# A change to a kernel

A Trainium2 kernel in raw Bass. Each change is traced through the code before it is run; then its result is given, and at the end why.

## The inputs

From the reference program:

~~~python
kernel_name = 'mk_early_fusion_d2_tok_img1024_r4_685913'
~~~

The reference program's inputs, by name, type and shape:

~~~text
x: float32 [16, 3, 96, 96]
txt: float32 [16, 128, 256]
L0_tok_cls_token: float32 [1, 1, 256]
L0_tok_cls_pos_embedding: float32 [1, 1, 256]
L0_tok_ln1_g: float32 [768]
L0_tok_ln1_b: float32 [768]
L0_tok_W: float32 [768, 256]
L0_tok_bias: float32 [256]
L0_tok_ln2_g: float32 [256]
L0_tok_ln2_b: float32 [256]
L0_attn_W_in: float32 [256, 560]
L0_attn_b_in: float32 [560]
L0_attn_A_log: float32 [16]
L0_attn_W_out: float32 [256, 256]
L0_attn_b_out: float32 [256]
L0_ffn_macro_w: float32 [256, 4]
L0_ffn_micro_w: float32 [4, 256, 2]
L0_ffn_gate_w: float32 [8, 256, 512]
L0_ffn_up_w: float32 [8, 256, 512]
L0_ffn_down_w: float32 [8, 512, 256]
L1_attn_Wq: float32 [256, 256]
L1_attn_bq: float32 [256]
L1_attn_Wk: float32 [256, 256]
L1_attn_bk: float32 [256]
L1_attn_Wv: float32 [256, 256]
L1_attn_bv: float32 [256]
L1_attn_Wf: float32 [256, 256]
L1_attn_bf: float32 [256]
L1_ffn_w1: float32 [4, 256, 1024]
L1_ffn_b1: float32 [4, 1024]
L1_ffn_w2: float32 [4, 1024, 256]
L1_ffn_b2: float32 [4, 256]
L1_ffn_wr: float32 [256, 4]
L1_ffn_br: float32 [4]
~~~

## The kernel

This version passes the check below. Parts that the changes do not touch are left out, as marked.

~~~python
from contextlib import ExitStack
import numpy as np
import concourse.bass as bass
from concourse import mybir
F32 = mybir.dt.float32
BF16 = mybir.dt.bfloat16
F16 = mybir.dt.float16
I32 = mybir.dt.int32
U32 = mybir.dt.uint32
ALU = mybir.AluOpType
ACT = mybir.ActivationFunctionType
AX = mybir.AxisListType.X
AXS = [mybir.AxisListType.X, mybir.AxisListType.XY]
P = 128
BATCH, TEXT, D = 16, 128, 256
GRID, PATCH, CH = 6, 16, 3
IMG = GRID * GRID + 1
SEQ = IMG + TEXT
PDIM = PATCH * PATCH * CH
PC = PDIM // P
KC = D // P
PER = 3
IT = -(-BATCH // PER)
IROWS = PER * IMG
IPAD = 112
LAST = BATCH - PER * (IT - 1)
NT = BATCH + IT
PB = IT * PER
NS = 16
SG = 3
SB = PB // SG
EPS = 1e-5
G0, E0, F0 = 4, 2, 512
# ... lines 34 to 38 left out
E1, F1, TOPK = 4, 1024, 2
# ... lines 40 to 46 left out
W1N = KC * F1 + (F1 // P) * D
# ... lines 48 to 53 left out
BACK = (((0, 2, BATCH),), ((1, 3, 1), (BATCH + 1, 1, 1)), ((4, BATCH - 4, 1), (BATCH + 2, IT - 2, 1)))
BESIDE = 2 * P
PADS, PETAB = 4, 5
ACT_ROWS = (6, 12)
# ... lines 58 to 62 left out
XW0 = G0 * E0 * W0N
CW = 1024
# ... lines 65 to 74 stand in the diff
def ceil_even(n):
    return n + n % 2
# ... lines 77 to 94 left out
        self.eng, self.sem, self.n, self.loop = eng, sem, 0, None
    def link(self, ins):
        ins.then_inc(self.sem, 1)
        if self.loop is None:
            self.n += 1
            self.eng.wait_ge(self.sem, self.n)
        else:
            self.loop[1] += 1
            self.eng.wait_ge(self.sem, self.loop[0] * self.loop[2] + (self.n + self.loop[1]))
# ... lines 104 to 124 left out
def batch_cols(view, t, rows):
# ... lines 126 to 128 left out
    part = view[:, :, bass.ds((t - BATCH) * (PER * SEQ), PER * SEQ)]
# ... lines 130 to 134 left out
def build(nc, txt, patches, wtok, cols, rows_a, consts, pe_table, wsmall, w0, wattn, rows_f, w1, wsmall1,
          b2rows, out):
    with ExitStack() as ctx:
        def sb(name, shape, dt=F32):
            return ctx.enter_context(nc.sbuf_tensor(name, shape, dt))
        def sem(name):
            return ctx.enter_context(nc.semaphore(name))
        h = sb("h", [P, NT, D])
        XW, YW = G0 * E0 * W0N, 16800
        X = sb("X", [P, XW])
        Y = sb("Y", [P, YW])
        stage = sb("stage", [P, 2, CW])
# ... lines 147 to 151 left out
        onesf = sb("onesf", [P, P])
        stats = sb("stats", [P, NT, 2, 6])
        mv = sb("mv", [P, NT, 2])
        rs4 = sb("rs4", [P, 4, NT])
        var, std, rstd, newt = (rs4[:, i, :] for i in range(4))
        yv = sb("yv", [P, NT])
        shift = sb("shift", [P, NT])
        groups = sb("groups", [P, SG + 1])
        ra = sb("ra", [P, 12, NT])
        rb = sb("rb", [P, 12, NT])
        rc = sb("rc", [P, 12, NT])
        oh = sb("oh", [P, TOPK, 4, NT])
        ohb = sb("ohb", [P, 4, NT], BF16)
        raf = ra.rearrange("p g t -> p (g t)")
# ... lines 166 to 172 stand in the diff
        minus = rc[:, 2 * TOPK:3 * TOPK, :]
# ... lines 174 to 176 left out
        slote = sb("slote", [P, SLOT1], I32)
        spare = sb("spare", [P, SLOT1])
        slot_at = sb("slot_at", [P, SLOT1])
        nearly = stage[:, 0, :].bitcast(BF16).rearrange("p (c n) -> p c n", n=P)
        PS = ctx.enter_context(nc.psum_tensor("PS", [P, 8, 512], F32))
# ... lines 182 to 185 left out
        source = sb("source", [P, SLOT1], U32)
# ... lines 187 to 268 left out
        w1h = end.take([W1W], F16)
# ... lines 270 to 304 left out
        def w0_high(n):
            return w0x[:, 2 * n * CW:(2 * n + 1) * CW]
        def w0_low(n):
            return w0x[:, (2 * n + 1) * CW:2 * (n + 1) * CW]
        def w0_part(first, n, low):
# ... lines 310 to 317 stand in the diff
        consts_loaded = sem("consts_loaded")
# ... lines 319 to 329 left out
        xni_ready = sem("xni_ready")
        image_tr = sem("image_tr")
# ... lines 332 to 342 stand in the diff
        dve_done = sem("dve_done")
# ... lines 344 to 346 left out
        gram_psum = sem("gram_psum")
# ... lines 348 to 358 left out
        sc_ready = sem("sc_ready")
        y_psum = sem("y_psum")
        z_psum = sem("z_psum")
        g_ready = sem("g_ready")
        o_psum = sem("o_psum")
        h_added = sem("h_added")
# ... lines 365 to 367 left out
        def w1_landed(e):
            return (w1_cast[0], 16) if e == 0 else (w1_cast[1], 16 * (E1 - 1))
# ... lines 370 to 459 left out
        BCD_TEXT = (4, 5, 0, 1, 6, 7)
# ... lines 461 to 467 stand in the diff
            for k in range(4):
# ... lines 469 to 479 left out
        def keep_clock(n, bank):
            for _ in range(n):
                nc.tensor.matmul(PS[:, bank, 0:P], onesb[:, :], onesb[:, :], start=True, stop=True)
# ... lines 483 to 488 left out
        def row_pieces(done):
            first, last = ACT_ROWS[done], (1 + done) * NT
            step = -(-(last - first) // PIECES[done])
            return [(c, min(c + step, last)) for c in range(first, last, step)]
        def act_rows(act, done, inrow):
# ... lines 494 to 499 left out
            nc.scalar.activation(inrow[:, 0:n, :], nearly[:, 0:n, :], ACT.Relu, bias=1.0, scale=-1.0).then_inc(act_hot, 1)
        def pe_slots(pe, done, n, tiles, inrow, intile):
# ... lines 502 to 505 left out
            for i in range(n):
                if i in pieces:
                    pe.wait_ge(hot_ready, earlier + pieces.index(i) + 1)
# ... lines 509 to 561 left out
        def dest_of_token(dve, chain, tiles, from_, to, taken):
            dve.wait_ge(consts_ready, PADS + 3 + SG)
# ... lines 564 to 566 left out
        def positions(dve, chain, choices, tiles, done, inrow, intile, pairs, singles):
# ... lines 568 to 632 left out
            from_, to = (tok[:, i, 0:tiles] for i in (1, 2))
# ... lines 634 to 637 left out
            chain.link(nc.vector.scalar_tensor_tensor(out=from_, in0=tile_, scalar=float(P), in1=from_, op0=ALU.mult,
                                                      op1=ALU.add))
            dest_of_token(dve, chain, tiles, from_, to, taken)
            chain.link(nc.vector.tensor_copy(dest[:, 0:tiles], to))
            dve.sem_inc(dest_ready, 1)
            alone = slice(2 * pairs, 2 * pairs + singles)
            chain.link(nc.vector.tensor_scalar(so[:, 1:4], so[:, 1:4], -1.0, float(last), ALU.mult, ALU.add))
# ... lines 645 to 648 left out
            chain.link(nc.vector.tensor_tensor(sf[:, alone], sf[:, alone], sg_, ALU.min))
            nc.vector.tensor_copy(slote[:, 0:tiles], sf).then_inc(slots_ready, 1)
# ... lines 651 to 671 stand in the diff
            bound(amax[:, 0:1])
            dve.sem_inc(amax_ready, 1)
        def dve_scale(dve, chain, layer):
            dve.wait_ge(amax_psum, layer + 1)
            top, scale_, un = amax[:, 2:3], hscale[:, 2 * layer:2 * layer + 1], hscale[:, 2 * layer + 1:2 * layer + 2]
            chain.link(nc.vector.tensor_reduce(top, PS[:, 5 - layer, 0:P], AX, ALU.max))
# ... lines 678 to 684 stand in the diff
            pe.wait_ge(amax_ready, layer + 1)
            nc.tensor.matmul(PS[:, 5 - layer, 0:P], amax[:, 0:1].broadcast_to([P, P]), k_ident, start=True, stop=True)\
# ... lines 687 to 792 left out
        def h0_parts(i, b):
# ... lines 794 to 797 left out
            s, half = b // 2, b % 2
# ... lines 799 to 801 left out
        def act_experts0(act):
            def split_x(i, slot):
                act.wait_ge(x_tr, i + 1)
                to, from_ = x0_parts(i, xh, slot)
                nc.scalar.activation(to, from_, ACT.Copy).then_inc(x_hi, 1)
            def nonlinear(i, b):
                act.wait_ge(gate_psum, step0(i, b))
                gate, _, to, _, _, _, _ = h0_parts(i, b)
                nc.scalar.activation(to, gate, ACT.Silu).then_inc(act_out, 1)
            def split_h(i, b):
# ... lines 812 to 815 left out
                _, _, _, _, whole, to, _ = h0_parts(i, b)
                nc.scalar.activation(to, whole, ACT.Copy, scale=hscale[:, 0:1]).then_inc(hT_hi, 1)
            def first_y(i, slot, j):
# ... lines 819 to 822 left out
                for a in range(tiles0(i)):
                    nc.scalar.activation(ybuf[:, slot, a, :], PS[:, Y_BANKS[0], a * D:(a + 1) * D], ACT.Copy,
                                         scale=wall[:, bass.ds(first0(i) + a, 1), 0]).then_inc(y_begun, 1)
# ... lines 826 to 855 left out
        def dve_experts0(dve, chain):
            def split_x(i, slot):
                dve.wait_ge(x_hi, i + 1)
                low, from_ = x0_parts(i, xl, slot)
                high, _ = x0_parts(i, xh, slot)
                nc.vector.tensor_tensor(low, from_, high, ALU.subtract).then_inc(x_lo, 1)
# ... lines 862 to 866 left out
            def combine(i, b):
                dve.wait_ge(up_psum, step0(i, b))
                dve.wait_ge(act_out, step0(i, b))
                _, up, gate, whole, _, _, _ = h0_parts(i, b)
                nc.vector.tensor_tensor(whole, up, gate, ALU.mult).then_inc(h_ready, 1)
            def split_h(i, b):
                dve.wait_ge(hT_hi, step0(i, b))
                _, _, _, _, whole, high, low = h0_parts(i, b)
                nc.vector.scalar_tensor_tensor(out=low, in0=whole, scalar=hscale[:, 0:1], in1=high, op0=ALU.mult,
                                               op1=ALU.subtract).then_inc(hT_lo, 1)
            def whole_y(i, slot):
                dve.wait_ge(y_done, i + 1)
                for a in range(tiles0(i)):
                    dve.wait_ge(y_begun, first0(i) + a + 1)
                    part = ybuf[:, slot, a, :].unsqueeze(1)
# ... lines 882 to 1012 left out
        def act_experts1(act):
            def split_x(i, slot):
                act.wait_ge(x1_tr, i + 1)
                to, from_ = x_parts(i, x1h, slot)
                nc.scalar.activation(to, from_, ACT.Copy).then_inc(x1_hi, 1)
# ... lines 1018 to 1029 left out
            def copy_y(i, slot, j):
                for a in range(tiles_of(i)):
# ... lines 1032 to 1034 left out
                    nc.scalar.activation(y1buf[:, slot, a, :], PS[:, 4 + a, 0:D], ACT.Copy,
                                         scale=wall1[:, bass.ds(first_tile(i) + a, 1)]).then_inc(y1_copied, 1)
# ... lines 1037 to 1047 left out
        def dve_experts1(dve, chain):
            def split_x(i, slot, j, e):
                dve.wait_ge(x1_hi, i + 1)
                low, from_ = x_parts(i, x1l, slot)
                high, _ = x_parts(i, x1h, slot)
                nc.vector.tensor_tensor(low, from_, high, ALU.subtract).then_inc(x1_lo, 1)
# ... lines 1054 to 1061 left out
            def split_h(i, s):
# ... lines 1063 to 1069 left out
                nc.vector.scalar_tensor_tensor(out=lo_, in0=act_, scalar=hscale[:, 2:3], in1=hi_, op0=ALU.mult,
                                               op1=ALU.subtract).then_inc(h1_lo, 1)
# ... lines 1072 to 1116 left out
        def sp_rest(sp):
            for t, n in ((0, BATCH), (BATCH, IT)):
                sp.wait_ge(h_added, t + n)
# ... lines 1120 to 1161 left out
        def pe_rest(pe):
            pe_gram(pe)
            pe_count(pe, 0)
            pe.wait_ge(rows_known, 1)
# ... lines 1166 to 1173 stand in the diff
            keep_clock(30, 6)
            pe_experts0(pe)
# ... lines 1176 to 1181 left out
        def dve_rest(dve, chain, scales, newton):
# ... lines 1183 to 1193 left out
            top, score, a, b = rc[:, 8, :], rc[:, 9, :], rc[:, 10, :], rc[:, 11, :]
# ... lines 1195 to 1197 left out
            chain.link(nc.vector.tensor_reduce(score, rb[:, 0:4, :].rearrange("p g t -> p t g"), AX, ALU.max))
# ... lines 1199 to 1202 left out
            micro = rb[:, 4:12, :].rearrange("p (g e) t -> p e g t", e=E0)
            for e in range(E0):
# ... lines 1205 to 1210 left out
            for e in range(E0):
# ... lines 1212 to 1218 stand in the diff
            dve_layer1(dve, chain, newton)
# ... lines 1220 to 1226 left out
        def bias_out(pe, e, parts=range(F1 // P)):
            n = 3 * parts[0]
            for c in parts:
                off = e * W1N + KC * F1 + c * D
                for g_, w_ in ((gbh, w1h), (gbh, w1l), (gbl, w1h)):
                    left = g_[:, e * (F1 // P) + c:e * (F1 // P) + c + 1].broadcast_to([P, P])
                    ins = nc.tensor.matmul(PS[:, C_BANKS[e // 2], (e % 2) * D:(e % 2 + 1) * D], left,
                                           w_[:, off:off + D], start=(n == 0), stop=(n == 3 * (F1 // P) - 1))
                    n += 1
            if e % 2 and n == 3 * (F1 // P):
# ... lines 1237 to 1240 left out
        AGGREGATED = (range(0, 3), range(3, 6), range(6, 9), (*range(9, 11), BATCH, BATCH + 1), (*range(11, 13), BATCH + 2, BATCH + 3))
# ... lines 1242 to 1248 stand in the diff
            def image(n):
# ... lines 1250 to 1260 left out
            def text(b, slot):
# ... lines 1262 to 1299 left out
            def transpose_p(b):
                part = b % PER
# ... lines 1302 to 1306 left out
                nc.tensor.transpose(PS[:, 4, 2 * P:3 * P], pB[:, part, :], k_ident).then_inc(pt_psum, 1)
            def values(b, slot):
                n, part = b // PER, b % PER
# ... lines 1310 to 1316 left out
                if part == PER - 1 or b == BATCH - 1:
                    pe.wait_ge(vi_copied, min(n + 2, IT))
# ... lines 1319 to 1387 left out
        def act_attention(act, roots, normal):
            def image(n):
                act.wait_ge(xi_tr, n + 1)
                nc.scalar.activation(xTi[:, :, n, :], PS[:, IMAGE_BANK[n], 0:KC * P].rearrange("p (k r) -> p k r", k=KC),
                                     ACT.Copy).then_inc(xTi_copied, 1)
            def beside(n):
                nc.scalar.activation(xTi[:, :, n, :], PS[:, 7, BESIDE:BESIDE + KC * P].rearrange("p (k r) -> p k r", k=KC),
                                     ACT.Copy).then_inc(xTi_copied, 1)
            def text(b, slot):
# ... lines 1397 to 1399 left out
                nc.scalar.activation(xTb[:, slot, :, IMG:SEQ], PS[:, 7, 0:KC * P].rearrange("p (k r) -> p k r", k=KC),
                                     ACT.Copy).then_inc(xTb_copied, 1)
            def exps(b):
                act.wait_ge(s_max, b + 1)
                nc.scalar.activation(nmax, smax, ACT.Copy, scale=-SCALE).then_inc(max_negated, 1)
# ... lines 1405 to 1410 left out
            def normalise_p(b, slot):
                act.wait_ge(rsum_ready, b + 1)
                own = pB[0:IMG, b % PER, b % PER * IMG:(b % PER + 1) * IMG]
                nc.scalar.activation(own, own, ACT.Copy, scale=rsum[0:IMG, slot, 1:2]).then_inc(p_normed, 1)
            def copy_pt(b):
                act.wait_ge(pt_psum, b + 1)
                part = b % PER
                to = (part + 1) * IMG
# ... lines 1419 to 1422 left out
            def copy_v(b, slot):
                act.wait_ge(v_psum, b + 1)
                nc.scalar.activation(vb[:, slot, :], PS[:, 2, 0:PAY1], ACT.Copy)
                nc.scalar.activation(base1[:, :, b:b + 1], PS[:, 2, PAY1:PAYV].unsqueeze(2), ACT.Copy).then_inc(v_copied, 1)
            def copy_vi(n):
# ... lines 1428 to 1430 left out
                nc.scalar.activation(base1[0:r, :, t:t + 1], PS[0:r, 5, PAY1:PAYV].unsqueeze(2), ACT.Copy).then_inc(vi_copied, 1)
            def negate(b):
                for n in range(b + 1 if b else 0, min(b + 2, W1W // CW)):
                    act.wait_ge(*w1_landed(n * CW // W1N))
                    nc.scalar.activation(w1l[:, n * CW:(n + 1) * CW], w1h[:, n * CW:(n + 1) * CW], ACT.Copy, scale=-1.0)\
                        .then_inc(w1_negated, 1)
# ... lines 1437 to 1439 left out
            nc.scalar.activation(bT.rearrange("p i k -> p (i k)"), PS[:, 6, 0:2 * KC], ACT.Copy).then_inc(prep_copied, 1)
# ... lines 1441 to 1445 left out
            nc.scalar.activation(sums1[:, 0:E1], PS[:, 6, 8 + KC * E1:8 + (KC + 1) * E1], ACT.Copy).then_inc(prep_copied, 1)
# ... lines 1447 to 1449 left out
            nc.scalar.activation(sums1[:, E1:2 * E1], PS[:, 2, D:PAY1], ACT.Copy).then_inc(prep_copied, 1)
# ... lines 1451 to 1480 left out
        def pool_attention(pool):
# ... lines 1482 to 1498 left out
            def cast(e):
                nc.gpsimd.dma_start(of_expert(w1h, e), of_expert(w1, e)).then_inc(w1_landed(e)[0], 16)
            def add(e):
                pool.wait_ge(w1_negated, (e + 1) * W1N // CW)
                nc.gpsimd.dma_start(of_expert(w1l, e), of_expert(w1, e), accum_op=ALU.add, max_dma_last_dim=4 * CW).then_inc(w1_whole(e)[0], 16)
# ... lines 1504 to 1527 left out
        def dve_attention(dve, chain, newton):
# ... lines 1529 to 1537 left out
            def norm_image(n):
                t = BATCH + n
                nc.vector.tensor_scalar(xnF[:, 2 + n, :], h[:, t, :], mv[:, t, 0:1], rstd[:, t:t + 1],
                                        ALU.subtract, ALU.mult).then_inc(xi_ready, 1)
# ... lines 1542 to 1554 left out
            def maxima(b):
# ... lines 1556 to 1558 left out
                nc.vector.tensor_reduce(smax[0:IMG, 1:2], sB1[0:IMG, :], AX, ALU.max).then_inc(s_max, 1)
# ... lines 1560 to 1576 left out
            nc.vector.tensor_tensor(gbl, gb1, gbh, ALU.subtract).then_inc(gb_split, 1)
# ... lines 1578 to 1596 left out
            def batch(b, slot):
# ... lines 1598 to 1618 left out
                if b == 6:
                    chain.link(nc.vector.tensor_tensor(newt, var, rstd, ALU.mult))
                    chain.link(nc.vector.tensor_tensor(old, over(mv[:, :, 0], E1), over_experts(sums1[:, 0:E1]), ALU.mult))
# ... lines 1622 to 1631 stand in the diff
                chain.link(nc.vector.tensor_tensor(raw1, base1, over(newt, E1), ALU.mult))
                chain.link(nc.vector.tensor_tensor(raw1, raw1, old, ALU.add))
# ... lines 1634 to 1660 left out
        def sp_layer1(sp):
            for t, n in ((0, BATCH), (BATCH, IT)):
                sp.wait_ge(h3_added, ADDED_TEXT[BATCH - 1] if t == 0 else ADDED_IMAGE[IT - 1])
# ... lines 1664 to 1691 left out
        def pe_layer1(pe):
# ... lines 1693 to 1698 left out
            bias_out(pe, 0, range(F1 // P // 2, F1 // P))
# ... lines 1700 to 1709 stand in the diff
            pe.wait_ge(dest_ready, 2)
            pe_scale(pe, 1)
            pe.wait_ge(c_copied, 1)
            keep_clock(45, 3)
# ... lines 1714 to 1716 left out
        def dve_layer1(dve, chain, newton):
# ... lines 1718 to 1722 left out
            def off_mean():
                chain.link(nc.vector.tensor_tensor(l2, over(mv[:, :, 0], E1), over_experts(sums1[:, 0:E1]), ALU.mult))
                chain.link(nc.vector.tensor_tensor(raw1, raw1, l2, ALU.subtract))
# ... lines 1726 to 1730 left out
            first_max(chain, lg, v1, oh[:, 0], rc[:, 0:4, :], rc[:, 4:8, :])
# ... lines 1732 to 1739 stand in the diff
            chain.link(nc.vector.reciprocal(ga, ra[:, 10, :]))
# ... lines 1741 to 1745 left out
            dve.sem_inc(pay_ready, 1)
# ... lines 1747 to 1755 stand in the diff
                chain.link(nc.vector.tensor_tensor(pairs_, rest1[:, 0:2, :], rest1[:, 2:4, :], ALU.add))
                chain.link(nc.vector.tensor_tensor(whole, pairs_[:, 0, :], pairs_[:, 1, :], ALU.add))
                chain.link(nc.vector.tensor_tensor(whole, whole, csum, ALU.add))
                chain.link(nc.vector.tensor_tensor(rest1[:, :, :], whole.unsqueeze(1).broadcast_to([P, E1, D]), rest1[:, :, :],
                                                   ALU.subtract))
# ... lines 1761 to 1763 left out
        def _(sp):
# ... lines 1765 to 1774 left out
            for q in range(2):
# ... lines 1776 to 1785 stand in the diff
        def _(pool):
# ... lines 1787 to 1794 left out
            for g in range(SG):
# ... lines 1796 to 1798 left out
            nc.gpsimd.tensor_scalar(spare[:, :], k_slot, float(P), float(TOKENS), ALU.mult, ALU.add).then_inc(consts_ready, 1)
            nc.gpsimd.tensor_scalar(slot_at[:, :], k_slot, float(P), None, ALU.mult)
            nc.gpsimd.tensor_copy(k_tile[:, NT:TOPK * NT], k_tile[:, 0:NT])
            pool.wait_ge(consts_ready, PADS + 2 + SG)
# ... lines 1803 to 1808 left out
            nc.gpsimd.tensor_tensor(petab[0:IPAD, :], petab[0:IPAD, :], r_b2[0:IPAD, :], ALU.add).then_inc(petab_ready, 1)
# ... lines 1810 to 1838 stand in the diff
            chain = Chain(act, act_done)
# ... lines 1840 to 1844 left out
            def normal(to, from_, t, rows):
                return nc.scalar.activation(to, from_, ACT.Identity, bias=shift[0:rows, t:t + 1], scale=rstd[0:rows, t:t + 1])
# ... lines 1847 to 1851 left out
            def copy_patch(j):
                if j >= 2:
                    act.wait_ge(tok_psum, j - 1)
                for half in range(2):
                    act.wait_ge(patch_tr, 2 * j + half + 1)
# ... lines 1857 to 1882 left out
            def copy_text(i):
                act.wait_ge(text_tr, i + 1)
                src = PS[:, i % 4, :].rearrange("p (b k r) -> p k b r", b=2, k=KC)
                to = xT[:, :, 2 * i * SEQ:2 * (i + 1) * SEQ].rearrange("p k (b s) -> p k b s", s=SEQ)[:, :, :, IMG:SEQ]
                nc.scalar.activation(to, src, ACT.Copy).then_inc(text_copied, 1)
            def move_text(n):
                g, b = n // 2, PER * (n % 2)
                act.wait_ge(bcd_psum, n + 1)
                for to, q in ((sD, 2), (sC, 1)):
                    part = to[32 * g:32 * g + 32, b * SEQ:(b + PER) * SEQ].rearrange("p (b s) -> p b s", s=SEQ)[:, :, IMG:SEQ]
# ... lines 1893 to 1915 left out
            nc.scalar.activation(boutT, PS[:, 6, 0:KC], ACT.Copy).then_inc(prep_copied, 1)
# ... lines 1917 to 1920 left out
            for j in range(IT):
                act.wait_ge(image_tr, j + 1)
                rows_ = tile_rows(BATCH + j)
                src = PS[:, IMAGE_TR[j], 0:KC * P].rearrange("p (k r) -> p k r", k=KC)[:, :, 0:rows_]
                nc.scalar.activation(batch_cols(xT, BATCH + j, rows_), src.rearrange("p k (b s) -> p k b s", s=IMG), ACT.Copy)\
# ... lines 1926 to 1928 left out
            for g in range(SG):
                act.wait_ge(bcd_psum, 6 + g + 1)
                nc.scalar.activation(sD[32 * g:32 * g + 32, :].rearrange("p (b s) -> p b s", s=SEQ)[:, :, 0:IMG],
                                     PS[64:96, BCD_IMAGE[g], 0:SB * IMG].rearrange("p (b s) -> p b s", s=IMG),
# ... lines 1933 to 1935 left out
            chain.link(nc.scalar.activation(sA[0:96, :], sA[0:96, :], ACT.Exp, scale=-1.0))
            nc.scalar.activation(sA[0:96, :], sA[0:96, :], ACT.Ln, bias=1.0).then_inc(sp_ready, 1)
# ... lines 1938 to 1956 stand in the diff
        @block.tensor
        def _(pe):
            def tr_patch(j):
# ... lines 1960 to 1962 left out
                for half in range(2):
                    for c in range(3):
                        ins = nc.tensor.transpose(PS[:, 1 + 2 * (j % 2) + half, c * IPAD:(c + 1) * IPAD],
                                                  pt[0:IPAD, j, (3 * half + c) * P:(3 * half + c + 1) * P],
# ... lines 1967 to 1986 left out
            def tr_text(i):
                pe.wait_ge(xnt_ready, 2 * i + 2)
                if i == 0:
                    pe.wait_ge(patch_copied, IT)
# ... lines 1991 to 2009 left out
            pe.wait_ge(tok_added, IT)
# ... lines 2011 to 2027 left out
            for j in range(IT):
                pe.wait_ge(xni_ready, j + 1)
# ... lines 2030 to 2046 left out
            def prepare_routes():
# ... lines 2048 to 2056 left out
                routes = cst[0:96, 0:96].rearrange("p (g r) -> p g r", g=SG)[:, :, NS:NS + NR]
                tiles_ = PS[:, 6, 0:NT * NR].rearrange("p (t r) -> p t r", r=NR)
                for b in range(SB + 2):
                    if b < SB:
                        to, left = tiles_[:, b:min(NT, b + SB * SG):SB, :], sC[0:96, b * SEQ + IMG:(b + 1) * SEQ]
                    else:
                        j = b - SB
                        to = tiles_[0:IROWS, BATCH + j:NT:2, :]
                        left = cI[0:96, j * IROWS:(j + 1) * IROWS]
                    ins = nc.tensor.matmul(to, left, routes, start=True, stop=True)
                ins.then_inc(prep_psum, 1)
            def scan_sum():
                pe.wait_ge(b_moved, 9)
                pe.wait_ge(d_moved, 9)
# ... lines 2071 to 2077 stand in the diff
            def z_matmul(i):
# ... lines 2079 to 2091 stand in the diff
                            ins = nc.tensor.matmul(out_, wz[:, k, m * P:(m + 1) * P], batch_cols(xT, t, rows_)[:, k],
                                                   start=(k == 0), stop=(k == KC - 1))
                ins.then_inc(z_psum, 1)
            def o_matmul(i):
                pe.wait_ge(g_ready, i + 1)
                if i >= 2:
                    pe.wait_ge(h_added, 2 * (i - 1))
                for a in range(2):
                    rows_ = tile_rows(2 * i + a)
                    if i == 1 and a == 1:
                        pe.wait_ge(base_ready, 2)
                    for k in range(KC):
                        ins = nc.tensor.matmul(PS[0:rows_, O_BANKS[(2 * i + a) % 4], 0:D + NR], gT[:, i % 2, k, a, 0:rows_],
                                               wox[:, k, :], start=(k == 0), stop=(k == KC - 1))
                ins.then_inc(o_psum, 1)
            pe.wait_ge(image_copied, IT)
# ... lines 2108 to 2121 stand in the diff
        @block.vector
        def _(dve):
# ... lines 2124 to 2225 left out
            for j in range(IT):
                t = BATCH + j
                nc.vector.tensor_scalar(xni[:, j, :], h[:, t, :], mv[:, t, 0:1], rstd[:, t:t + 1], ALU.subtract, ALU.mult)\
                    .then_inc(xni_ready, 1)
            for n in range(6):
                g, b = n // 2, PER * (n % 2)
                dve.wait_ge(bcd_psum, n + 1)
                part = sB[32 * g:32 * g + 32, b * SEQ:(b + PER) * SEQ].rearrange("p (b s) -> p b s", s=SEQ)[:, :, IMG:SEQ]
                nc.vector.tensor_scalar(part, PS[0:32, BCD_TEXT[n], 0:PER * TEXT].rearrange("p (b s) -> p b s", s=TEXT),
                                        c_bcd[0:32, :], None, ALU.add).then_inc(b_moved, 1)
            for g in range(SG):
                dve.wait_ge(bcd_psum, 6 + g + 1)
                each = lambda ap: ap.rearrange("p (b s) -> p b s", s=IMG)
                to = sB[32 * g:32 * g + 32, :].rearrange("p (b s) -> p b s", s=SEQ)[:, :, 0:IMG]
                nc.vector.tensor_scalar(to, each(PS[0:32, BCD_IMAGE[g], 0:SB * IMG]), c_bcd[0:32, :], None, ALU.add)
                ins = nc.vector.tensor_scalar(cI[32 * g:32 * g + 32, :], PS[32:64, BCD_IMAGE[g], 0:SB * IMG], c_bcd[32:64, :],
# ... lines 2242 to 2245 left out
            def add_bout(t, n):
                rows_ = h[:, t:t + n, :]
# ... lines 2248 to 2253 stand in the diff
            nc.vector.scalar_tensor_tensor(out=sD[0:96, :], in0=sD[0:96, :], scalar=0.0, in1=sA[0:96, :],
# ... lines 2255 to 2263 left out
            for rows_, t0, t1 in ((P, 0, BATCH), (IROWS, BATCH, NT)):
                ins = nc.vector.tensor_tensor(raw[0:rows_, :, t0:t1], in_bank[0:rows_, :, t0:t1],
                                              over_tiles(std_)[0:rows_, :, t0:t1], ALU.mult)
# ... lines 2267 to 2271 left out
            for lo, hi, at_, cc in ((0, IMG, 0, by_batch(cI, IMG)), (IMG, SEQ, SB * IMG, by_batch(sC, SEQ)[:, :, IMG:SEQ])):
                nc.vector.tensor_tensor(sA[0:96, at_:at_ + SB * (hi - lo)].rearrange("p (b s) -> p b s", b=SB),
# ... lines 2274 to 2279 left out
            nc.vector.tensor_tensor(raw, raw, old, ALU.add).then_inc(base_ready, 1)
# ... lines 2281 to 2288 stand in the diff
                    t = 2 * i + a
                    rows_ = tile_rows(t)
                    from_ = PS[0:rows_, O_BANKS[t % 4], :]
                    nc.vector.scalar_tensor_tensor(out=h[0:rows_, t, :], in0=from_[:, 0:D], scalar=yv[0:rows_, t:t + 1],
                                                   in1=h[0:rows_, t, :], op0=ALU.mult, op1=ALU.add)
                    nc.vector.scalar_tensor_tensor(out=rc[0:rows_, :, t], in0=from_[:, D:D + NR], scalar=yv[0:rows_, t:t + 1],
                                                   in1=rc[0:rows_, :, t], op0=ALU.mult, op1=ALU.add).then_inc(h_added, 1)
                for a in range(2):
                    t = 2 * i + a
                    dve.wait_ge(h_added, t + 1)
                    nc.vector.bn_stats(stats[:, t, 0, :], h[:, t, :]).then_inc(stats_ready, 1)
                if i:
                    dve.wait_ge(stats_ready, 2 * i)
                    for t in (2 * i - 2, 2 * i - 1):
                        ins = nc.vector.bn_aggr(mv[:, t, :], stats[:, t, 0, :])
# ... lines 2304 to 2309 stand in the diff
def position_table():
# ... lines 2311 to 2340 left out
def chunks(w, parts):
# ... lines 2342 to 2350 left out
def lay_out(i):
# ... lines 2352 to 2371 left out
    w0 = np.concatenate([np.concatenate([chunks(f["L0_ffn_gate_w"][e], KC).reshape(P, -1),
# ... lines 2373 to 2409 left out
~~~

## The check

Each version is built for the chip and then run in the instruction-level simulator with its race detector on. The run must end, and the outputs must be finite and agree with the reference within bounds. A version can fail by a data race, a semaphore race, a deadlock, NaN or inf, wrong values, a read of memory that it has not written, or a refusal by the build. The simulator fills memory that was never written with NaN and refuses most reads of bytes that still belong to an earlier tile. The race detector takes semaphore waits and drains, with what follows from them, as order. Queue order serves between TensorE's matmuls and transposes, except in the row-tile case below; on another engine it does not order a compute instruction's write after an earlier compute instruction's read, whatever the distance. It also counts as data races, when nothing orders them, two engines on one PSUM bank and 32-partition quadrant, reads included; two matmuls from different row tiles of one tiling mode into one bank and quadrant; and two Pool instructions in which different Q7 cores both read or both write the same 16 partitions, the cores being counted from each operand's start partition. A wait on an engine's compute instruction covers its earlier compute instructions. Most reads of SBUF or PSUM bytes last written under another tensor's name are refused, padding included.

## Change 1, to the kernel above

~~~diff
--- before.py
+++ after.py
@@ -65,10 +65,11 @@
 SCALE = float(D) ** -0.5
 NATT = 4 * KC * D + 3 * SEQ + P + SEQ
 NSM1 = 4 * KC + (F1 // P) * E1 + E1
-W0C, CAST, ADDED = XW0 // CW, 4, 4
-BY_ACT = range(8, W0C)
-NEGATED = (0, 2, 2, 2, 2, 2, 2, 2, 2, 0, 0)
-GRAM = 256
+W0C, CAST = XW0 // CW, 4
+BY_DVE, BY_ACT = (0, 2, 4), (1, 3, 5)
+BESIDE_GELU = (0, 4, 0, 2, 2, 2, 2)
+BESIDE_SUMS = (2, 2, 2, 2)
+GRAM, ROOT = 256, 64.0
 NR = G0 + G0 * E0
 AHEAD = 2
 SAT = 17.0
@@ -166,7 +167,6 @@
         sm = sb("sm", [P, 32])
         hscale = sb("hscale", [P, 4])
         amax = sb("amax", [P, 4])
-        tops = sb("tops", [P, G0 * E0])
         gates = sb("gates", [P, TOPK, NT])
         posf = sb("posf", [P, TOPK, NT])
         pos = sb("pos", [P, TOPK, NT], I32)
@@ -310,8 +310,6 @@
             return w0x[:, 2 * first * CW:2 * (first + n) * CW].rearrange("p (c h n) -> p c h n", h=2, n=CW)[:, :, low, :]
         def w0_source(first, n):
             return w0[:, first * CW:(first + n) * CW].rearrange("p (c n) -> p c n", n=CW)
-        def w0_rounded(n):
-            return (own_high, n + 1) if n < BY_ACT[0] else (w0_cast[(n - BY_ACT[0]) // CAST], 16)
         def in_w0(off):
             return off // CW * 2 * CW + off % CW
         patches_loaded = [sem(f"patches_loaded{i}") for i in range(3)]
@@ -332,11 +330,9 @@
         image_copied = sem("image_copied")
         b_moved = sem("b_moved")
         d_moved = sem("d_moved")
-        w0_cast = [sem(f"w0_cast{i}") for i in range(len(BY_ACT) // CAST)]
-        own_loaded = [sem(f"own_loaded{i}") for i in range(2)]
-        own_high = sem("own_high")
-        own_split = sem("own_split")
-        w0_negated = sem("w0_negated")
+        w0_cast = [sem(f"w0_cast{i}") for i in range(W0C // CAST)]
+        dve_negated = sem("dve_negated")
+        act_negated = sem("act_negated")
         w0_added = sem("w0_added")
         consts_ready = sem("consts_ready")
         rows_known = sem("rows_known")
@@ -461,7 +457,8 @@
         IMAGE_TR = (2, 3, 4, 5, 2, 3)
         BCD_IMAGE = (0, 1, 6)
         TEXT_NEEDS = [min(BATCH // 2, (PER * n + 2) // 2 + 1) for n in range(6)]
-        Z_BANKS = (2, 3, 1)
+        Z_BANKS = (2, 3, 1, 7, *((2, 3, 1) * 3)[0:NT // 2 - 4])
+        SCAN_AT = 400
         O_BANKS = (4, 5, 0, 6)
         block = ctx.enter_context(nc.Block())
         def summed(eng):
@@ -651,21 +648,23 @@
         def pe_gram(pe):
             for e in range(G0 * E0):
                 for u in range(2):
-                    pe.wait_ge(*w0_rounded(3 * e + u))
+                    pe.wait_ge(w0_cast[(3 * e + u) // CAST], 16)
                     for n in range(KC * F0 // P):
                         part = w0_high(3 * e + u)[:, n * P:(n + 1) * P]
                         ins = nc.tensor.matmul(PS[:, 7, GRAM:GRAM + P], part, part, start=(e == 0 and u == 0 and n == 0),
                                                stop=(e == G0 * E0 - 1 and u == 1 and n == KC * F0 // P - 1))
             ins.then_inc(gram_psum, 1)
-        def dve_gram(dve, chain):
+        def pe_gram1(pe):
+            blocks = [e * W1N + n * P for e in range(E1) for n in range(KC * F1 // P)]
+            for at_ in blocks:
+                part = w1h[:, at_:at_ + P]
+                ins = nc.tensor.matmul(PS[:, 7, GRAM:GRAM + P], part, part, start=(at_ == blocks[0]), stop=(at_ == blocks[-1]))
+            ins.then_inc(gram_psum, 1)
+        def dve_gram(dve, chain, layer):
             squares = rb.rearrange("p g t -> p (g t)")[:, 0:P]
-            dve.wait_ge(gram_psum, 1)
+            dve.wait_ge(gram_psum, layer + 1)
             chain.link(nc.vector.tensor_tensor(squares, PS[:, 7, GRAM:GRAM + P], k_ident, ALU.mult))
             return squares
-        def top_of_half(e, half):
-            at_ = e * W1N + half * CW
-            return nc.vector.tensor_reduce(tops[:, 2 * e + half:2 * e + half + 1], w1h[:, at_:at_ + CW], AX, ALU.max,
-                                           apply_absolute_value=True)
         def dve_bound(dve, chain, weights, bound):
             chain.link(nc.vector.tensor_reduce(amax[:, 0:1], weights, AX, ALU.max,
                                                apply_absolute_value=True))
@@ -678,7 +677,7 @@
             if layer == 0:
                 chain.link(nc.vector.tensor_scalar(un, top, float(D) / 2 ** 16, 1e-20, ALU.mult, ALU.max))
             else:
-                chain.link(nc.vector.tensor_scalar(un, top, 1.0 / 2 ** 15, 1e-20, ALU.mult, ALU.max))
+                chain.link(nc.vector.tensor_scalar(un, top, ROOT / 2, 1.0 / 2 ** 15, ALU.add, ALU.mult))
             chain.link(nc.vector.reciprocal(scale_, un))
             dve.sem_inc(scale_ready, 1)
         def pe_scale(pe, layer):
@@ -1166,8 +1165,7 @@
             keep_clock(32, 4)
             pe_slots(pe, 0, NT, SLOT0, inrow0, intile0)
             keep_clock(45, 4)
-            pe.wait_ge(own_split, BY_ACT[0])
-            pe.wait_ge(w0_added, 16 * len(BY_ACT) // ADDED)
+            pe.wait_ge(w0_added, 16 * W0C // CAST)
             pe.wait_ge(slots_ready, 1)
             pe.wait_ge(dest_ready, 1)
             pe_scale(pe, 0)
@@ -1212,7 +1210,7 @@
                 chain.link(nc.vector.tensor_tensor(pay[:, :, D + e], u[:, e, :], a, ALU.mult))
             dve.sem_inc(pay_ready, 1)
             positions(dve, chain, 1, SLOT0, 0, inrow0, intile0, PAIRS0, SINGLES0)
-            dve_bound(dve, chain, dve_gram(dve, chain), lambda a_: None)
+            dve_bound(dve, chain, dve_gram(dve, chain, 0), lambda a_: None)
             dve_scale(dve, chain, 0)
             dve_experts0(dve, chain)
             dve_attention(dve, chain, newton)
@@ -1242,7 +1240,6 @@
         LAST_STATS = (13, 14, 15, NT - 2, NT - 1)
         IMAGE_BIAS = (1, 2, 3, 7, 8, 9)
         IMAGE_BESIDE = {4: 2, 8: 3, 9: 4, 10: 5}
-        TOPS_IN = (7, 8, 9, 10, 11, 12, 14)
         ADDED_TEXT = [b + 1 + b // PER for b in range(BATCH)]
         ADDED_IMAGE = [(PER + 1) * (n + 1) for n in range(IT - 1)] + [NT]
         def pe_attention(pe):
@@ -1622,10 +1619,6 @@
                     chain.link(nc.vector.tensor_tensor(old, old, over_experts(sums1[:, E1:2 * E1]), ALU.add))
                 if b > 9:
                     moments(AGGREGATED[b - 10])
-                if b in TOPS_IN:
-                    e, half = divmod(TOPS_IN.index(b), 2)
-                    dve.wait_ge(*w1_landed(e))
-                    top_of_half(e, half)
             def logit_base():
                 dve.wait_ge(v_copied, BATCH)
                 dve.wait_ge(vi_copied, IT)
@@ -1700,10 +1693,12 @@
             for e in range(1, E1):
                 pe.wait_ge(*w1_whole(e))
                 bias_out(pe, e)
+            pe.wait_ge(*w1_landed(E1 - 1))
+            pe_gram1(pe)
             pe_count(pe, 1)
             biases_rest()
             pe.wait_ge(rows_known, 2)
-            keep_clock(85, 3)
+            keep_clock(50, 3)
             pe_slots(pe, 1, TOPK * NT, SLOT1, inrow1, intile1)
             keep_clock(40, 3)
             pe.wait_ge(slots_ready, 2)
@@ -1732,8 +1727,6 @@
             chain.link(nc.vector.scalar_tensor_tensor(out=l2, in0=oh[:, 0], scalar=-1e30, in1=lg, op0=ALU.mult, op1=ALU.add))
             first_max(chain, l2, v2, oh[:, 1], rc[:, 0:4, :], rc[:, 4:8, :])
             nc.vector.tensor_tensor(rb[:, 1, :], v2, v1, ALU.subtract).then_inc(logits_ready, 1)
-            dve.wait_ge(*w1_landed(E1 - 1))
-            top_of_half(E1 - 1, 1)
             dve.wait_ge(sig_ready, 2)
             ga, gb_ = gates[:, 0, :], gates[:, 1, :]
             chain.link(nc.vector.tensor_scalar(ra[:, 10, :], rb[:, 0, :], 1.0, None, ALU.add))
@@ -1747,9 +1740,9 @@
             positions(dve, chain, TOPK, SLOT1, 1, inrow1, intile1, PAIRS1, SINGLES1)
             def add_bias(a_):
                 chain.link(nc.vector.tensor_reduce(amax[:, 3:4], c_b1c, AX, ALU.max, apply_absolute_value=True))
-                chain.link(nc.vector.scalar_tensor_tensor(out=a_, in0=a_, scalar=float(D), in1=amax[:, 3:4],
+                chain.link(nc.vector.scalar_tensor_tensor(out=a_, in0=a_, scalar=float(D) / (2 * ROOT), in1=amax[:, 3:4],
                                                           op0=ALU.mult, op1=ALU.add))
-            dve_bound(dve, chain, tops[:, 0:2 * E1], add_bias)
+            dve_bound(dve, chain, dve_gram(dve, chain, 1), add_bias)
             def rest_of_outputs():
                 dve.wait_ge(c_copied, 1)
                 pairs_, whole = y1buf[:, 0], y1buf[:, 1, 0, :]
@@ -1776,10 +1769,6 @@
                 sp.dma_start(h[:, 8 * q:8 * q + 8, :], txt[8 * q:8 * q + 8].rearrange("b s d -> s b d"))\
                     .then_inc(text_loaded[q], 16)
             sp.dma_start(wsm[:, :], wsmall).then_inc(wsm_loaded, 16)
-            for n in range(BY_ACT[0]):
-                if n >= 2:
-                    sp.wait_ge(own_split, n - 1)
-                sp.dma_start(stage[:, n % 2, :], w0[:, n * CW:(n + 1) * CW]).then_inc(own_loaded[n % 2], 16)
             sp_rest(sp)
             store_out(sp)
         @block.gpsimd
@@ -1810,29 +1799,25 @@
             pool.wait_ge(petab_ready, 4)
             nc.gpsimd.tensor_tensor(petab[0:IPAD, :], petab[0:IPAD, :], r_cls[0:IPAD, :], ALU.add).then_inc(petab_ready, 1)
             pool.wait_ge(petab_ready, 5)
+            def cast(g):
+                nc.gpsimd.dma_start(w0_part(CAST * g, CAST, 0), w0_source(CAST * g, CAST)).then_inc(w0_cast[g], 16)
+            cast(0)
             pool.wait_ge(wsm_loaded, 16)
             nc.gpsimd.tensor_copy(wbcd_pad, wr0).then_inc(petab_ready, 1)
             nc.gpsimd.tensor_copy(wox[:, :, 0:D], wout).then_inc(petab_ready, 1)
-            def cast(g):
-                first = BY_ACT[0] + CAST * g
-                nc.gpsimd.dma_start(w0_part(first, CAST, 0), w0_source(first, CAST)).then_inc(w0_cast[g], 16)
-            def add(first):
-                pool.wait_ge(w0_negated, first + ADDED - BY_ACT[0])
-                nc.gpsimd.dma_start(w0_part(first, ADDED, 1), w0_source(first, ADDED), accum_op=ALU.add).then_inc(w0_added, 16)
-            for g in range(len(BY_ACT) // CAST):
-                if BY_ACT[0] + CAST * g == (XW - BATCH * D) // CW:
+            def add(g):
+                if g in BY_DVE:
+                    pool.wait_ge(dve_negated, CAST * (BY_DVE.index(g) + 1))
+                else:
+                    pool.wait_ge(act_negated, CAST * (BY_ACT.index(g) + 1))
+                nc.gpsimd.dma_start(w0_part(CAST * g, CAST, 1), w0_source(CAST * g, CAST), accum_op=ALU.add)\
+                    .then_inc(w0_added, 16)
+            for g in range(1, W0C // CAST):
+                if g == (XW - BATCH * D) // CW // CAST:
                     pool.wait_ge(text_tr, BATCH // 2)
                 cast(g)
-            pool.wait_ge(xni_ready, IT)
-            for n in range(BY_ACT[0]):
-                pool.wait_ge(own_loaded[n % 2], 16 * (n // 2 + 1))
-                nc.gpsimd.tensor_copy(w0_high(n), stage[:, n % 2, :]).then_inc(own_high, 1)
-                pool.wait_ge(own_high, n + 1)
-                nc.gpsimd.tensor_tensor(w0_low(n), stage[:, n % 2, :], w0_high(n), ALU.subtract).then_inc(own_split, 1)
-                if n == BY_ACT[0] - 2:
-                    add(BY_ACT[0])
-            for first in range(BY_ACT[0] + ADDED, W0C, ADDED):
-                add(first)
+            for g in range(W0C // CAST):
+                add(g)
             pool_rest(pool)
         @block.scalar
         def _(act):
@@ -1938,19 +1923,18 @@
             act.wait_ge(delta_ready, 1)
             nc.scalar.activation(sA[0:96, :], sD[0:96, :], ACT.Exp, scale=c_nega).then_inc(decay_ready, 1)
             def negate(n):
-                act.wait_ge(*w0_rounded(n))
-                nc.scalar.activation(w0_low(n), w0_high(n), ACT.Copy, scale=-1.0).then_inc(w0_negated, 1)
-            chunk = BY_ACT[0]
+                act.wait_ge(w0_cast[n // CAST], 16)
+                nc.scalar.activation(w0_low(n), w0_high(n), ACT.Copy, scale=-1.0).then_inc(act_negated, 1)
+            chunks = [CAST * g + n for g in BY_ACT for n in range(CAST)]
             for i in range(NT // 2):
-                for n in range(chunk, chunk + NEGATED[i]):
-                    negate(n)
-                chunk += NEGATED[i]
+                for n in range(BESIDE_GELU[i] if i < len(BESIDE_GELU) else 0):
+                    negate(chunks.pop(0))
                 act.wait_ge(z_psum, i + 1)
                 if i >= 2:
                     act.wait_ge(o_psum, i - 1)
                 for m in range(KC):
                     ins = nc.scalar.activation(gT[:, i % 2, m, :, :],
-                                               PS[:, Z_BANKS[i % 3], :].rearrange("p (t m r) -> p m t r", t=2, m=KC)[:, m],
+                                               PS[:, Z_BANKS[i], :].rearrange("p (t m r) -> p m t r", t=2, m=KC)[:, m],
                                                ACT.Gelu, bias=c_bz[:, m:m + 1])
                 ins.then_inc(g_ready, 1)
             act_rest(act, roots, normal)
@@ -2071,7 +2055,8 @@
                 for b in range(SB + 2):
                     text = b < SB
                     c, n = (SB * IMG + b * TEXT, TEXT) if text else ((b - SB) * IROWS, IROWS)
-                    to = PS[0:n, 7, b:b + SB * SG:SB] if text else PS[0:n, 7, SB * SG + b - SB:SB * SG + IT:2]
+                    at_ = SCAN_AT + b if text else SCAN_AT + SB * SG + b - SB
+                    to = PS[0:n, 6, at_:SCAN_AT + SB * SG + (0 if text else IT):SB if text else 2]
                     pe.wait_ge(sc_ready, 2 if text else 1)
                     ins = nc.tensor.matmul(to, sA[0:96, c:c + n], groups[0:96, 0:SG], start=True, stop=True)
                 ins.then_inc(y_psum, 1)
@@ -2079,13 +2064,13 @@
                 if i == 2:
                     pe.wait_ge(b_moved, 8)
                     pe.wait_ge(d_moved, 8)
-                if i >= 3:
-                    pe.wait_ge(g_ready, i - 2)
+                if i >= 4:
+                    pe.wait_ge(g_ready, i - 3 if i < 7 else i - 2)
                 for a in range(2):
                     t = 2 * i + a
                     rows_ = tile_rows(t)
                     for m in range(KC):
-                        out_ = PS[:, Z_BANKS[i % 3], (a * KC + m) * P:(a * KC + m) * P + rows_]
+                        out_ = PS[:, Z_BANKS[i], (a * KC + m) * P:(a * KC + m) * P + rows_]
                         if rows_ != P:
                             out_ = out_.rearrange("p (b s) -> p b s", s=IMG)
                         for k in range(KC):
@@ -2108,14 +2093,17 @@
             for i in range(3):
                 z_matmul(i)
             prepare_routes()
-            keep_clock(60, 7)
+            z_matmul(3)
+            keep_clock(8, 5)
             pe.wait_ge(base_ready, 1)
             o_matmul(0)
+            z_matmul(4)
             scan_sum()
-            for i in range(3, NT // 2):
+            o_matmul(1)
+            for i in range(5, NT // 2):
                 z_matmul(i)
-                o_matmul(i - 2)
-            for i in range(NT // 2 - 2, NT // 2):
+                o_matmul(i - 3)
+            for i in range(NT // 2 - 3, NT // 2):
                 o_matmul(i)
             pe.sem_inc(xn_tr, AHEAD)
             pe_rest(pe)
@@ -2248,6 +2236,12 @@
                 nc.vector.tensor_tensor(rows_, rows_, r_bout.unsqueeze(1).broadcast_to([P, n, D]), ALU.add)\
                     .then_inc(bout_added, 1)
             dve.wait_ge(xnt_ready, BATCH)
+            chunks = [CAST * g + n for g in BY_DVE for n in range(CAST)]
+            def negate(n):
+                dve.wait_ge(w0_cast[n // CAST], 16)
+                nc.vector.tensor_scalar(w0_low(n), w0_high(n), -1.0, None, ALU.mult).then_inc(dve_negated, 1)
+            for _ in range(CAST):
+                negate(chunks.pop(0))
             add_bout(0, 8)
             add_bout(8, 8)
             dve.wait_ge(sp_ready, 1)
@@ -2281,8 +2275,8 @@
             dve.wait_ge(base_ready, 2)
             dve.wait_ge(bout_added, 2)
             dve.wait_ge(y_psum, 1)
-            nc.vector.tensor_copy(yv[0:IROWS, BATCH:NT], PS[0:IROWS, 7, SB * SG:SB * SG + IT])
-            chain.link(nc.vector.tensor_copy(yv[:, 0:BATCH], PS[:, 7, 0:BATCH]))
+            nc.vector.tensor_copy(yv[0:IROWS, BATCH:NT], PS[0:IROWS, 6, SCAN_AT + SB * SG:SCAN_AT + SB * SG + IT])
+            chain.link(nc.vector.tensor_copy(yv[:, 0:BATCH], PS[:, 6, SCAN_AT:SCAN_AT + BATCH]))
             for i in range(NT // 2):
                 dve.wait_ge(o_psum, i + 1)
                 for a in range(2):
@@ -2304,6 +2298,8 @@
                     chain.link(ins)
                 if i == 1:
                     add_bout(BATCH, IT)
+                for _ in range(BESIDE_SUMS[i] if i < len(BESIDE_SUMS) else 0):
+                    negate(chunks.pop(0))
                 if i == BATCH // 2 - 1:
                     dve.wait_ge(bout_added, 3)
             dve_rest(dve, chain, scales, newton)
~~~

### Trace

**Step 1. Hunks in order.**
- Constants: W0C = 24 chunks (XW0/CW, if W0N is the 3 chunks per expert that `3 * e + u` indicates). CAST is 4. BY_DVE, BESIDE_GELU, BESIDE_SUMS and ROOT appear, and BY_ACT is redefined; ADDED and NEGATED go.
- `tops` and `w0_rounded` are removed. Semaphores own_loaded, own_high, own_split and w0_negated go; dve_negated and act_negated come, and w0_cast has 6 entries.
- Z_BANKS has 11 entries and SCAN_AT is 400.
- pe_gram waits on w0_cast; pe_gram1 is new in bank 7, columns 256:384; dve_gram takes a layer; the layer-1 `un` changes.
- pe_rest waits for w0_added 96. TOPS_IN and top_of_half go. keep_clock 85 becomes 50. add_bias is rescaled.
- SP loses the stage loads. Pool casts six groups, then adds six.
- ACT negates groups 1, 3, 5 between Gelus and reads Z_BANKS[i].
- scan_sum moves from bank 7 to bank 6, columns 400 up; z_matmul waits change; PE order changes.
- DVE negates groups 0, 2, 4 and reads yv from bank 6.

**Step 2. Chunk counts.** BESIDE_GELU sums to 0+4+0+2+2+2+2 = 12, and ACT's list holds 3*4 = 12. DVE pops 4 early, then BESIDE_SUMS gives 8, total 12. Neither list is popped when it is already empty. Pool's add(0) needs dve_negated 4, add(1) act_negated 4, add(2) dve_negated 8, add(5) act_negated 12. Each is reached. w0_added gets 6*16 = 96 = 16*24//4, which closes pe_rest's wait.

**Step 3. Removed waits.** own_split gated SP, PE and nothing else in print; its waits are all gone. pe_gram for e=0..7, u=0..1 touches chunk 3e+u up to 22, group 5 at most, so `w0_cast[(3 * e + u) // CAST]` stays in range. Only one DMA increments each w0_cast, so 16 means landed.

**Step 4. Z banks.** The tuple is (2,3,1,7,2,3,1,2,3,1,2). z4 reuses bank 2 from z0 and waits g_ready 1. z5 waits 2 (bank 3 from z1), z6 waits 3 (bank 1 from z2). z7 reuses bank 2 from z4 and waits 5; z8 waits 6, z9 waits 7, z10 waits 8 (bank 2 from z7). All match the Gelu that freed the bank. z3 in bank 7: BCD_TEXT[5] = 7 was read by the sixth text moves, and z2 already waited b_moved 8 and d_moved 8. That is closed by those waits.

**Step 5. Deadlock in the new order?** PE: z0 z1 z2, routes, z3, o0, z4, scan, o1, z5, o2, z6, o3, z7, o4, z8 and so on. ACT's Gelu i needs z_psum i+1 and o_psum i-1. z6 needs g_ready 3, so Gelu 2, so o_psum 1: o0 is earlier. z7 needs Gelu 4, so o_psum 3: o2 is earlier. z10 needs Gelu 7, so o_psum 6: o5 is earlier. o2 needs h_added 2, which needs y_psum 1 and o_psum 1: both earlier. No cycle is visible here. DVE's early negate needs w0_cast[0], which Pool issues before any wait on DVE's negation. ACT's four negates before Gelu 1 need w0_cast[1], issued without a wait on Gelu.

**Step 6. scan_sum against the route reads in bank 6.** prepare_routes writes columns 0:264 of bank 6, and DVE reads them in `in_bank[0:rows_, :, t0:t1]`. scan_sum waits sc_ready 2 before its first matmul. The sA products appear after the in_bank reads on DVE; their increments are in lines left out. If they carry sc_ready, the wait covers the earlier reads. Lines 2274 to 2278 are not visible, so nothing is claimed about them.

**Step 7. yv against o_matmul(1) in bank 6.** The new read is
`chain.link(nc.vector.tensor_copy(yv[:, 0:BATCH], PS[:, 6, SCAN_AT:SCAN_AT + BATCH]))`, with the IROWS copy before it. These follow DVE's waits on base_ready 2, bout_added 2 and y_psum 1.
On PE the order is `scan_sum()`, `o_matmul(1)`. For i=1: wait g_ready 2; a=0 writes tile 2 in O_BANKS[2] = 0; a=1 waits `base_ready, 2` and writes tile 3 in O_BANKS[3] = 6, columns 0:268, rows 0:128.
Does anything order that matmul after the yv copies? The h_added wait is `if i >= 2`, so it does not apply. base_ready 2 is incremented by `tensor_tensor(raw, raw, old, ...)`, which is before the yv copies on DVE. g_ready 2 comes from Gelu 1, which waits z_psum 2 and no o_psum, and negations that wait only casts. y_psum goes from PE to DVE, the opposite direction. So no path exists from the copies to the matmul.
Could the copies be ordered after it? They wait y_psum 1, incremented before o_matmul(1). DVE waits for o_psum 2 only at its i=1. No path either.
Columns 400:424 and 0:268 do not overlap, but the Trainium skill (PSUM) says a different address in the same bank and quadrant still collides, reads included. All four quadrants are shared. Formerly the sums were in bank 7, which neither o nor z matmuls used, so this conflict is new.

**Step 8. Later tiles in bank 6.** Tile 7 belongs to o3 and waits h_added 4, which is after the yv copies on DVE. Only tile 3 is exposed.

**Step 9. Layer-1 bound.** g is the diagonal of the Gram sum; 16*sqrt(g) <= 256g/(2*64) + 32. add_bias forms 256/128*g + bias, and dve_scale adds ROOT/2 = 32, then divides by 2^15. The arithmetic is a valid bound. dve_gram(…, 1) waits gram_psum 2, which pe_gram1 increments before pe_slots, and its writing of `rb` comes after positions. f16 operands into fp32 PSUM are legal.

**Step 10. Early casts.** Chunks 0 to 7 of w0x are now written earlier, by cast(0) and cast(1). What else lay in those bytes, if anything, is in lines left out, so no finding rests on it. Group 5 keeps `text_tr` at g = 20480/1024/4... corrected: (24576-4096)//1024//4 = 5, matching the old chunk 20 start.

**Step 11. Weighing.** The counts, rotation of Z banks, queue order and bound all hold. The bank 6 access in step 7 has no ordering in either direction on any schedule: DVE reads the scan sums while PE may write tile 3 of the output product. The detector counts that as a data race. The values would probably agree, since the columns are disjoint, so the forecast is a PSUM bank race, met at o_matmul(1).

Verdict before the run: it fails with a data race (chance of passing: 5 in 100).

### Result

The version failed with a data race.

~~~text
PsumBankConflict: PSUM bank conflict (core 0): PE WRITE(PS) and the earlier DVE READ(PS) both use PSUM bank 6, partitions 0-31, and nothing orders them: the earlier instruction is DVE instruction #184 and engine PE is only synchronized with DVE instructions through #182.
Prior Instruction I-12605 : DVE TensorTensor out=[dt.float32@rb_set:[[264, 128], [1, 264]]] in=[dt.float32@PS_set+3372:[[4096, 128], [1, 12], [0, 22]], dt.float32@onesf_set:[[128, 128], [0, 12], [1, 22]]] op=AluOpType.mult  update:S[dve_done]++1
Current Instruction I-2516 :  PE Matmult wait:S[sc_ready]>=2 out=[dt.float32@PS_set+3472:[[4096, 128], [6, 3]]] in=[dt.float32@groups_set:[[4, 96], [1, 3]], dt.float32@Y_set+3192:[[16800, 96], [1, 128]]] start_tensor_calc=True stop_tensor_calc=True tile_size=(128, 128) tile_position=(0, 0) 
~~~

## Trying a fix

The prior DVE line reads PS+3372, which is 6*512+300: bank 6, column 300, 12 values broadcast over the 22 tiles into rb. The current PE line is scan_sum's first text matmul at PS+3472, column SCAN_AT = 400 of that bank. Its `sc_ready` 2 covers DVE only through #182, likely the second sA product; the read is #184, in a left-out line. The change set this off by moving the sums from bank 7 to bank 6. scan_sum must wait for the last DVE read of the route results; `base_ready` 2, on the later `raw` sum, covers it. The sibling is step 7's: tile 3 of o_matmul(1) must follow both yv copies, so a semaphore raised after their chain link replaces its wait.

~~~diff
--- before.py
+++ after.py
@@ -354,4 +354,5 @@
         decay_ready = sem("decay_ready")
         sc_ready = sem("sc_ready")
+        scan_read = sem("scan_read")
         y_psum = sem("y_psum")
         z_psum = sem("z_psum")
@@ -2051,4 +2052,5 @@
                 ins.then_inc(prep_psum, 1)
             def scan_sum():
+                pe.wait_ge(base_ready, 2)
                 pe.wait_ge(b_moved, 9)
                 pe.wait_ge(d_moved, 9)
@@ -2085,5 +2087,5 @@
                     rows_ = tile_rows(2 * i + a)
                     if i == 1 and a == 1:
-                        pe.wait_ge(base_ready, 2)
+                        pe.wait_ge(scan_read, 1)
                     for k in range(KC):
                         ins = nc.tensor.matmul(PS[0:rows_, O_BANKS[(2 * i + a) % 4], 0:D + NR], gT[:, i % 2, k, a, 0:rows_],
@@ -2278,4 +2280,5 @@
             nc.vector.tensor_copy(yv[0:IROWS, BATCH:NT], PS[0:IROWS, 6, SCAN_AT + SB * SG:SCAN_AT + SB * SG + IT])
             chain.link(nc.vector.tensor_copy(yv[:, 0:BATCH], PS[:, 6, SCAN_AT:SCAN_AT + BATCH]))
+            dve.sem_inc(scan_read, 1)
             for i in range(NT // 2):
                 dve.wait_ge(o_psum, i + 1)
~~~

Both bank 6 handovers are now ordered: route reads before scan_sum, yv copies before tile 3. No cycle shows: DVE raises `base_ready` 2 before it waits for `y_psum`, and PE raises `y_psum` before o_matmul(1). The change drops more semaphores than it adds, so one more fits. What remains is a hidden second fault: the early casts into chunks 0 to 7, or pe_gram1 in bank 7 beside left-out readers. That keeps the forecast moderate. Chance of passing: 69 in 100.

The patched version passed the check.

The patched version passed with both bank 6 handovers ordered, and the check met no further fault; it was not run on a chip. The patch cures the fault and keeps the sums in bank 6. It gives up overlap: PE now holds `scan_sum` until the `raw` sum, and tile 3 until both `yv` copies. That `base_ready` 2 covers the read was a guess at left-out lines. No run tested the tile 3 hunk alone.

## Why change 1 failed

The rule comes from the check and from the Trainium skill's PSUM page: two engines on one bank and 32-partition quadrant need an order, reads included, even where their columns are disjoint. Before the change the sums lay in bank 7, so neither the route reads nor tile 3 shared a bank with them.

By the skill page a chip would be harmed if the two accesses overlap: PSUM_COLLISION, and colliding readers mostly get wrong data. Whether they overlap in time on a chip was not measured.

The trace in hindsight. Step 7 decided the verdict with a different pair from the reported one: the `yv` copies against tile 3 of `o_matmul(1)`. Both come from moving the sums into bank 6. By the printed waits that pair is unordered too, but no run reported it: the first stopped earlier, and the patched version already orders it.

Step 11 is false in "met at o_matmul(1)": the reported write is in `scan_sum`, which PE issues before it. Its "values would probably agree, since the columns are disjoint" does not hold for colliding reads on a chip, per the PSUM page.

Step 6 asked the right question but considered only columns 0:264 and left the cover of `sc_ready` open; the result settled that. Step 10 made no finding, since the other users of those bytes are in left-out lines. The patched version keeps the early casts and passed, so the check found no fault in them.

To carry over. When a small PSUM result is moved to another bank, list every other engine's reads and writes of that bank in the 32-partition quadrants that the result uses, at any column. Check that the waits before the new write cover the last of those on each engine that come before it, and that the next writer, and any later reader on another engine, is ordered against the write and the reader of the result.
